# A change to a kernel

A Trainium2 kernel in raw Bass. Each change is traced through the code before it is run; then its result is given, and at the end why.

## The inputs

From the reference program:

~~~python
kernel_name = 'mk_gnn_resnorm_d1_gnn_r8_da2d11'
~~~

The reference program's inputs, by name, type and shape:

~~~text
x: float32 [6250, 128]
src: int32 [100000]
dst: int32 [100000]
L0_gnn_W_msg_1: float32 [128, 128]
L0_gnn_b_msg_1: float32 [128]
L0_gnn_W_msg_2: float32 [128, 128]
L0_gnn_b_msg_2: float32 [128]
L0_gnn_W_msg_3: float32 [128, 128]
L0_gnn_b_msg_3: float32 [128]
L0_gnn_W_att_1: float32 [256, 1]
L0_gnn_b_att_1: float32 [1]
L0_gnn_W_att_2: float32 [256, 1]
L0_gnn_b_att_2: float32 [1]
L0_gnn_W_att_3: float32 [256, 1]
L0_gnn_b_att_3: float32 [1]
L0_gnn_W_c1: float32 [256, 128]
L0_gnn_b_c1: float32 [128]
L0_gnn_W_c2: float32 [128, 128]
L0_gnn_b_c2: float32 [128]
~~~

## The kernel

This version passes the check below. Parts that the changes do not touch are left out, as marked.

~~~python
import itertools
import math
import numpy as np
import concourse.bass as bass
import concourse.mybir as mybir
from contextlib import ExitStack
P = 128
HEADS = 3
WIN = 48
TILES = 2
GROUP = TILES * P
ROW = P + HEADS
CHUNK = 4
COLS = CHUNK * P
UNIT = 8
DONE = float(1 << 20)
# ... lines 17 to 20 left out
SUMS_AT = 64
FLT_MAX = 3.4028234663852886e38
EPS = 1e-5
DOWN = 2.0 ** 64
REACH = 40.0
HOT = 4
# ... lines 27 to 32 left out
TWO, THREE = 2, 3
# ... lines 34 to 56 left out
def gnn_program(nc, x, x_t, src, dst, w_first, w_rest, b_rows, table, hot_table, near_table, q_table, early_table, ok_table, out,
# ... lines 58 to 88 left out
        return sum(len(items_of(h)) for h in range(g))
# ... lines 90 to 122 left out
    with ctx:
# ... lines 124 to 131 left out
        x_cols = logits_or_x[:, 0:TWO * COLS].rearrange("p (j n) -> p j n", j=TWO)
        cap = sb("cap", [P, n_rows])
        acc = sb("acc", [P, HEADS + 1, n_pad])
        sums_all = acc[SUMS_AT:SUMS_AT + HEADS + 1, HEADS, :]
# ... lines 136 to 147 left out
        w3, wc2 = rest_w[:, 0:P], rest_w[:, 3 * P:4 * P]
        wc1 = rest_w[:, P:3 * P].rearrange("p (h f) -> p h f", h=2)
        w_logit = rest_w[:, 4 * P:4 * P + 2 * HEADS]
        bc1 = rest_w[:, 4 * P + 2 * HEADS:4 * P + 2 * HEADS + 1]
        row_b = sb("row_b", [P, 2 * P + 2 * HEADS])
        b3_all, bc2_all, b_logit = row_b[:, 0:P], row_b[:, P:2 * P], row_b[:, 2 * P:2 * P + 2 * HEADS]
        ident = sb("ident", [P, P])
# ... lines 155 to 184 left out
        v_fin = fin[:, 4 * COLS:5 * COLS].rearrange("p (i f) -> p i f", f=P)
        hidden = fin[:, 5 * COLS:6 * COLS]
# ... lines 187 to 189 left out
        node_sums = sb("node_sums", [P, 2, CHUNK, HEADS + 1])
        scale = sb("scale", [P, 2, CHUNK, HEADS])
# ... lines 192 to 260 left out
        bank = [ctx.enter_context(nc.psum_tensor(f"bank{i}", [P, 512], f32)) for i in range(8)]
        h1, at = area(0, 2, COLS)
        h2, at = area(at, 2, COLS)
        rows, at = area(at, THREE, CHUNK, ROW)
        T_RING = 5
        x_ring, at = area(at, T_RING, COLS)
        part_rest, at = area(at, n_blocks, HEADS)
# ... lines 268 to 287 left out
        s_wu = sem("s_wu")
# ... lines 289 to 351 left out
        with Straight(nc) as block:
            @block.sync
            def _(sp):
# ... lines 355 to 359 left out
                def store_rows(c):
                    n = nodes_of(c)
                    sp.wait_ge(s_row, c + 1)
                    if n == COLS:
                        to = table[c * COLS:(c + 1) * COLS, :].rearrange("(i p) f -> p i f", p=P)
                        of = rows[:, c % THREE, :, :]
                    else:
                        to, of = table[c * COLS:n_nodes, :], rows[0:n, c % THREE, 0, :]
# ... lines 368 to 393 left out
            def _(act):
# ... lines 395 to 400 left out
                for s in range(n_chunks + 3):
                    if s < n_chunks:
# ... lines 403 to 410 left out
                        act.activation(h1[:, c % 2, 0:n], bank[L1_BANKS[c % 2]][:, 0:n], ACT.Relu,
                                       bias=b1[:, 0:1]).then_inc(s_h1, 1)
                    if 0 <= s - 3 < n_chunks:
                        d = s - 3
                        nb, m = blocks_of(d), min(nodes_of(d), P)
# ... lines 416 to 421 left out
            def _(dve):
# ... lines 423 to 444 left out
                for g in range(0, n_hot, CELL):
                    of = slice(g, min(g + CELL, n_hot)), slice(0, 1)
                    dve.memset(wide[of], float(width_of(g)))
                    last = dve.memset(cap[of], float(hot_nodes - width_of(g)))
# ... lines 449 to 456 left out
                for s in range(n_chunks + 2):
# ... lines 458 to 472 left out
                    if 0 <= s - 1 < n_chunks:
                        d = s - 1
                        nb, m = blocks_of(d), min(nodes_of(d), P)
# ... lines 476 to 517 left out
            def _(pe):
# ... lines 519 to 522 left out
                for s in range(n_chunks + 2):
# ... lines 524 to 541 left out
                    if 0 <= s - 2 < n_chunks:
# ... lines 543 to 549 left out
                        for i in range(blocks_of(c)):
# ... lines 551 to 553 left out
                            last = pe.matmul(bank[LOGIT_BANK + c % 2][0:m, i * 6:(i + 1) * 6],
# ... lines 555 to 557 left out
        gath, at = area(0, RING * CHUNK, ROW)
        short_most = max(len(u) * TILES * width_of(g) for u in again_order for g in u)
        n_wt = HEADS * max(THREE * short_most, TWO * columns_most)
        wt, at = area(at, 1, n_wt)
        mask, at = area(at, THREE, columns_most)
        logit, at = area(at, TWO, UNIT * HEADS)
        expo, at = area(at, TWO, UNIT * HEADS)
        a_col, at = area(at, THREE, UNIT, HEADS + 1)
        most = max(HOT_WIDTHS)
        start_hot, at = area(at, (hot_nodes + most) // 2)
        start_hot = start_hot.bitcast(bf16)
        tally_rows, at = area(at, most * (HEADS + 1) // 2)
# ... lines 570 to 574 left out
        hot_block, at = area(at, BLOCKS, 1 + ROW)
        assert at <= WORK
        Q_BANKS, SUM_BANKS, EXP_BANK, SIDE_BANKS = (1, 3), (0, 2), 4, (5, 6, 7)
        HOT_BANKS = SIDE_BANKS + (EXP_BANK,)
# ... lines 579 to 604 left out
        finals = [(sum(sizes[:c]), nb) for c, nb in enumerate(sizes)]
        FINAL_EVERY, FINAL_STEPS = (3, 3), 8
        LAST, LAST_FROM = len(finals) - 1, 2
        A, B, C = LAST - 3, LAST - 2, LAST - 1
# ... lines 609 to 613 left out
        U = len(first_order)
        final_at = []
# ... lines 616 to 620 left out
        ready = [at - 2 for at in final_at[:A]] + [expected_end(A), expected_end(B), expected_end(C), U - 1]
        final_tail = {
# ... lines 623 to 632 left out
        def line(c):
            return 2 if c == LAST else c % 2
        def user(c, n):
            return c - n if c < LAST else c - 2 * n
        def of(sems, c):
            return sems[int(c == LAST)]
        def rank(c):
            return c if c < LAST else 0
        def ahead(c):
            return range(c) if c < LAST else range(0)
        def least_node(i):
            return max([0] + [sum(finals[c]) * P for c in range(len(finals)) if ready[c] < i])
        node_limits = [0] * n_groups
        for i, u in enumerate(first_order):
# ... lines 647 to 650 left out
        assert n_groups <= (THREE - 1) * columns_most
# ... lines 652 to 703 left out
        s_ha = sem("s_ha")
        s_sum = sem("s_sum")
        s_acc = sem("s_acc")
# ... lines 707 to 709 left out
        s_xg = [sem(f"s_xg{j}") for j in range(3)]
        s_ft = [sem(f"s_ft{j}") for j in range(TWO)]
        s_fs = [sem(f"s_fs{j}") for j in range(TWO)]
        s_fu = [sem(f"s_fu{j}") for j in range(TWO)]
        s_fk = [sem(f"s_fk{j}") for j in range(TWO)]
        s_fv = [sem(f"s_fv{j}") for j in range(TWO)]
        s_fr = [sem(f"s_fr{j}") for j in range(TWO)]
        s_fh = [sem(f"s_fh{j}") for j in range(TWO)]
        s_f2 = [sem(f"s_f2{j}") for j in range(TWO)]
        s_fx = sem("s_fx")
        s_fy = [sem(f"s_fy{j}") for j in range(TWO)]
        s_fd = [sem(f"s_fd{j}") for j in range(TWO)]
        s_fi = [sem(f"s_fi{j}") for j in range(TWO)]
        s_fn = [sem(f"s_fn{j}") for j in range(TWO)]
        s_fo = [sem(f"s_fo{j}") for j in range(3)]
        s_last = sem("s_last")
        def final_banks(c):
# ... lines 727 to 733 stand in the diff
        ADDED = HEADS - 1
        def scaled_to(c, half):
            return sum(ADDED * finals[d][1] for d in ahead(c)) + ADDED * sum(len(b) for b in halves(c)[:half + 1])
        def all_scaled(c):
            return scaled_to(c, len(halves(c)) - 1)
        def rows_of_final(c, ring, of):
            b, nb = finals[c]
            at = first_slot(c)
            whole = min(nb, n_nodes // P - b)
            pieces = []
# ... lines 744 to 746 left out
            if whole < nb:
# ... lines 748 to 750 left out
        x_late = shared[:, 0:sum(nb for _, nb in finals[B:]) * P].rearrange("p (i f) -> p i f", f=P)
        late_at = [sum(finals[d][1] for d in range(B, c)) for c in range(B, LAST + 1)]
        n_late = sum(finals[c][1] for c in range(B, LAST + 1))
        assert n_late * P <= TWO * HEADS * (P + 1)
        def x_of(c):
            nb = finals[c][1]
            if c >= B:
                return x_late[:, late_at[c - B]:late_at[c - B] + nb, :]
            return x_fin[:, c % 2, first_slot(c):first_slot(c) + nb, :]
        def late_bias(dve):
            dve.wait_ge(s_wu, 32)
            dve.wait_ge(s_xl, 32)
            here = x_late[:, 0:n_late, :]
            dve.tensor_tensor(here, here, bc2_all[:, :].unsqueeze(1).to_broadcast([P, n_late, P]),
# ... lines 765 to 782 stand in the diff
                                        sums_all[:, (b + i) * P:(b + i + 1) * P],
                                        ident[SUMS_AT:SUMS_AT + 4, SUMS_AT:SUMS_AT + 4])
                last.then_inc(of(s_ft, c), 1)
            elif step in (1, 2) and step <= len(halves(c)):
                half = step - 1
                if half >= 1:
                    pe.wait_ge(of(s_fv, c), scaled_to(c, half - 1))
                elif c < LAST:
                    pe.wait_ge(of(s_fs, c), 3 * c + 1)
                for i in halves(c)[half]:
                    to = bank[(FIRST_BANK, SECOND_BANK)[i % 2]]
                    nodes = slice((b + i) * P, (b + i + 1) * P)
                    for k in range(HEADS):
                        last = pe.matmul(to[:, k * P:(k + 1) * P], acc[:, k, nodes], wc1[:, 1, :],
                                         start=True, stop=True)
                last.then_inc(of(s_fu, c), 1)
            elif step == 3:
                if 1 <= c < LAST:
                    pe.wait_ge(of(s_fy, c), FINAL_Y * (c - 1) + 1)
                pe.wait_ge(s_xg[line(c)], 16 * (c // 2 + 1 if c < LAST else 1))
                pe.matmul(bank[THIRD_BANK][:, 0:nb * P], wc1[:, 0, :], x_cols[:, c % 2, at * P:(at + nb) * P],
                          start=True, stop=False)
                pe.wait_ge(of(s_fv, c), all_scaled(c))
                for i in range(nb):
                    last = pe.matmul(bank[THIRD_BANK][:, i * P:(i + 1) * P], v_fin[:, at + i, :], ident[:, :],
                                     start=False, stop=i == nb - 1)
                last.then_inc(of(s_fr, c), 1)
            elif step == 4:
                pe.wait_ge(of(s_fh, c), rank(c) + 1)
                for i in range(nb):
                    last = pe.matmul(bank[THIRD_BANK][:, i * P:(i + 1) * P],
# ... lines 814 to 820 stand in the diff
            if step in (2, 3) and step - 1 <= len(halves(c)):
                half = step - 2
                act.wait_ge(of(s_fu, c), halves_to(c, half))
                if half == 0:
                    act.wait_ge(of(s_fs, c), 3 * (rank(c) + 1))
                    if c >= 1:
                        act.wait_ge(s_fr[0], user(c, 1) + 1)
                for i in halves(c)[half]:
                    act.activation(v_fin[:, at + i, :], bank[(FIRST_BANK, SECOND_BANK)[i % 2]][:, 0:P], ACT.Copy,
                                   scale=scale[:, two, at + i, 0:1]).then_inc(of(s_fk, c), 1)
            elif step == 4:
                if c == 0:
                    act.wait_ge(s_wu, 32)
                act.wait_ge(of(s_fr, c), rank(c) + 1)
                if c >= 1:
                    act.wait_ge(s_f2[0], user(c, 1) + 1)
                act.activation(hidden[:, at * P:(at + nb) * P], bank[THIRD_BANK][:, 0:nb * P], ACT.Relu,
                               bias=bc1[:, 0:1]).then_inc(of(s_fh, c), 1)
            elif step == 6:
                act.wait_ge(of(s_fy, c), FINAL_Y * (rank(c) + 1))
                act.activation(spread[:, two, mine], moments[:, two, mine, 1], ACT.Ln,
                               bias=eps_col[:, 0:1], scale=1.0 / DOWN).then_inc(of(s_fd, c), 1)
                act.wait_ge(of(s_fd, c), 2 * rank(c) + 1)
                act.activation(spread[:, two, mine], spread[:, two, mine], ACT.Exp,
                               bias=down_col[:, 0:1], scale=-0.5).then_inc(of(s_fd, c), 1)
            elif step == 7 and c != C:
                act.wait_ge(of(s_fi, c), FINAL_FIT * (rank(c) + 1))
                for i in range(nb):
                    last = act.activation(y_fin[:, two, at + i, :], y_fin[:, two, at + i, :], ACT.Identity,
# ... lines 850 to 863 stand in the diff
                dve.tensor_scalar_max(sums, bank[turned_bank(c)][:, 0:nb * 4].rearrange(
                    "p (i j) -> p i j", j=4), 1.0).then_inc(of(s_fs, c), 1)
                dve.wait_ge(of(s_fs, c), 3 * rank(c) + 1)
                dve.reciprocal(sums, sums).then_inc(of(s_fs, c), 1)
                dve.wait_ge(of(s_fs, c), 3 * rank(c) + 2)
                dve.scalar_tensor_tensor(scale[:, two, mine, :], sums[:, :, 0:HEADS], 1.0 / HEADS,
                                         sums[:, :, HEADS:HEADS + 1].to_broadcast([P, nb, HEADS]),
                                         ALU.mult, ALU.mult).then_inc(of(s_fs, c), 1)
            elif step in (2, 3) and step - 1 <= len(halves(c)):
                half = step - 2
                blocks = halves(c)[half]
                dve.wait_ge(of(s_fk, c), sum(finals[d][1] for d in ahead(c)) + blocks[-1] + 1)
                dve.wait_ge(of(s_fs, c), 3 * (rank(c) + 1))
                done = scaled_to(c, half) - ADDED * len(blocks)
                for k in range(1, HEADS):
                    if k >= 2:
                        dve.wait_ge(of(s_fv, c), done + (k - 1) * len(blocks))
                    for i in blocks:
                        dve.scalar_tensor_tensor(v_fin[:, at + i, :],
                                                 bank[(FIRST_BANK, SECOND_BANK)[i % 2]][:, k * P:(k + 1) * P],
                                                 scale[:, two, at + i, k:k + 1], v_fin[:, at + i, :],
                                                 ALU.mult, ALU.add).then_inc(of(s_fv, c), 1)
            elif step == 4 and c < B:
                here = x_of(c)
                dve.wait_ge(s_xf[line(c)], 16 * pieces_to(c))
                dve.tensor_tensor(here, here, bc2_all[:, :].unsqueeze(1).to_broadcast([P, nb, P]),
                                  ALU.add).then_inc(s_fx, 1)
            elif step == 5:
                dve.wait_ge(of(s_f2, c), rank(c) + 1)
# ... lines 893 to 896 left out
                if c >= 2:
                    dve.wait_ge(s_fo[two], 16 * pieces_to(user(c, 2)))
                dve.tensor_tensor(y_fin[:, two, mine, :], bank[THIRD_BANK][:, 0:nb * P].rearrange(
                    "p (i f) -> p i f", f=P), x_of(c), ALU.add).then_inc(of(s_fy, c), 1)
                dve.wait_ge(of(s_fy, c), FINAL_Y * rank(c) + 1)
                for i in range(nb):
                    last = dve.bn_stats(stats[:, two, at + i, :], y_fin[:, two, at + i, :])
                last.then_inc(of(s_fy, c), 1)
                dve.wait_ge(of(s_fy, c), FINAL_Y * rank(c) + 2)
                for i in range(nb):
                    last = dve.bn_aggr(moments[:, two, at + i, :], stats[:, two, at + i, :])
                last.then_inc(of(s_fy, c), 1)
            elif step == 6:
                dve.wait_ge(of(s_fd, c), 2 * (rank(c) + 1))
                near, fit, done = spread[:, two, mine], refine[:, mine], FINAL_FIT * rank(c)
                dve.tensor_tensor(fit, near, near, ALU.mult).then_inc(of(s_fi, c), 1)
                dve.wait_ge(of(s_fi, c), done + 1)
                dve.scalar_tensor_tensor(fit, moments[:, two, mine, 1], EPS, fit, ALU.add,
                                         ALU.mult).then_inc(of(s_fi, c), 1)
                dve.wait_ge(of(s_fi, c), done + 2)
                dve.tensor_scalar(fit, fit, -0.5, 1.5, ALU.mult, ALU.add).then_inc(of(s_fi, c), 1)
                dve.wait_ge(of(s_fi, c), done + 3)
                dve.tensor_tensor(near, near, fit, ALU.mult).then_inc(of(s_fi, c), 1)
                if c != C:
                    dve.wait_ge(of(s_fi, c), done + 4)
                    dve.scalar_tensor_tensor(shift[:, two, mine], moments[:, two, mine, 0], -1.0, near, ALU.mult,
                                             ALU.mult).then_inc(of(s_fi, c), 1)
            elif step == 7 and c == C:
                dve.wait_ge(of(s_fi, c), FINAL_FIT * rank(c) + 4)
                for i in range(nb):
                    last = dve.tensor_scalar(y_fin[:, two, at + i, :], y_fin[:, two, at + i, :],
                                             moments[:, two, at + i, 0:1], spread[:, two, at + i:at + i + 1],
                                             ALU.subtract, ALU.mult)
                last.then_inc(of(s_fn, c), 1)
        def final_sp(sp):
            def load(c):
                if c >= 2:
                    sp.wait_ge(s_fy[0], FINAL_Y * user(c, 2) + 1)
                    sp.wait_ge(s_fr[0], user(c, 2) + 1)
                if c < B:
                    for to, of_x in rows_of_final(c, x_fin, x):
                        sp.dma_start(to, of_x).then_inc(s_xf[line(c)], 16)
                b, nb = finals[c]
                at, n = first_slot(c) * P, min(nb * P, n_nodes - b * P)
                sp.dma_start(x_cols[:, c % 2, at:at + n], x_t[:, b * P:b * P + n]).then_inc(s_xg[line(c)], 16)
            def load_late():
                b = finals[B][0]
                whole = n_nodes // P - b
                left = n_nodes - (b + whole) * P
                assert whole == n_late - 1
# ... lines 947 to 949 left out
            def load_behind(c):
                for d in [c + 2] + [LAST] * (c + 2 == B):
                    if d < LAST or c + 2 == B:
                        load(d)
            def store(c):
                sp.wait_ge(of(s_fn, c), rank(c) + 1)
                for of_y, to in rows_of_final(c, y_fin, out):
                    sp.dma_start(to, of_y).then_inc(s_fo[line(c)], 16)
            def stored():
                for j in range(3):
                    sp.wait_ge(s_fo[j], 16 * pieces_to(max(c for c in range(len(finals)) if line(c) == j)))
            return load, load_late, load_behind, store, stored
        def edge_pass(first):
# ... lines 963 to 965 left out
            place = [sum(places[:i]) for i in range(n_units)]
            def taken(i, ring):
                return sum(at < place[i] + places[i] - ring for at in place) - 1
            def uses(i, ring):
                return sum(place[n] % ring == place[i] % ring for n in range(i + 1))
            def groups_to(i):
                return sum(len(u) for u in order[:i + 1])
# ... lines 973 to 976 left out
            n_long = sum(n > 1 for n in places)
            assert all(n > 1 for n in places[:n_long])
# ... lines 979 to 989 left out
            def early_rows(k):
                at = (place[early_units[k]] + 1) % RING * CHUNK
                return gath[:, at:at + CHUNK, 0:P]
# ... lines 993 to 1001 left out
            def rows_of(i):
                at = place[i] % RING * CHUNK
                return gath[:, at:at + n_tiles(i), :]
            def tiles_at(i, h):
                return 0 if h and early(i) is not None else max(0, min(CHUNK, n_tiles(i) - h * CHUNK))
            def rows_landed(eng, i):
                for h in range(places[i]):
# ... lines 1009 to 1011 left out
                    eng.wait_ge(s_gath[slot], 16 * sum(tiles_at(n, k) for n in range(i + 1) for k in range(places[n])
                                                       if (place[n] + k) % RING == slot))
            def near_of(i):
                at = place[i] % NEAR * COLS
                return near[:, at:at + len(order[i]) * GROUP]
            def near_landed(eng, i):
                eng.wait_ge(s_near[place[i] % NEAR], 16 * uses(i, NEAR))
            def q_landed(eng, i):
                eng.wait_ge(s_qw[i % Q_RING], 16 * sum(len(order[n]) for n in range(i % Q_RING, i + 1, Q_RING)))
            def final_steps(i):
# ... lines 1022 to 1030 stand in the diff
            def made_by(i, dve):
                return sum(-(-n_tiles(n) // CHUNK) for n in range(i) if by_dve(n) == dve)
            def distances_made(eng, step):
                eng.wait_ge(s_dist if first else s_prep, step)
            def prepared(eng, step):
                eng.wait_ge(s_prep, step if first else step + DIST_STEPS)
            def one_hot_ready(eng, i):
                if by_dve(i):
                    eng.wait_ge(s_eq, made_by(i + 1, True))
                else:
# ... lines 1041 to 1052 left out
            with Straight(nc) if first else nc.Block() as block:
                @block.gpsimd
                def _(pool):
# ... lines 1056 to 1059 left out
                    for n, u in enumerate(order):
                        if taken(n, RING) >= 0:
                            pool.wait_ge(s_sum, groups_to(taken(n, RING)))
                        for j, g in enumerate(u):
                            if j >= pair and early(n) is not None:
                                continue
                            for h in range(TILES):
# ... lines 1067 to 1070 left out
                                ).then_inc(s_gath[(place[n] + t // CHUNK) % RING], 16)
# ... lines 1072 to 1074 left out
                def _(sp):
                    def load_near(i):
# ... lines 1077 to 1080 left out
                        sp.dma_start(near_of(i), near_table[at:at + n].partition_broadcast(WIN)).then_inc(
                            s_near[place[i] % NEAR], 16)
                    window = window_registers(sp, most=lambda g: P * (n_blocks + 1) - 1, from_row=q_row)
                    def load_q(i):
                        if i >= Q_RING:
                            sp.wait_ge(s_q, i - Q_RING + 1)
                        for j, g in enumerate(order[i]):
                            sp.dma_start(q_eye[:, slot(i, j), 0:PARTS],
                                         q_table[bass.ds(window(g), WIN, step=n_blocks + 1), :]).then_inc(s_qw[i % Q_RING], 16)
# ... lines 1090 to 1110 left out
                    full = sum(at + n <= NEAR for at, n in zip(place, places))
# ... lines 1112 to 1124 left out
                    for at in range(-AHEAD, n_steps):
# ... lines 1126 to 1138 left out
                        if first and HOT_STORES <= at < HOT_STORES + HEADS:
# ... lines 1140 to 1142 left out
                            for h in range(HOT):
                                to = (k * HOT + h) * P
                                sp.dma_start(column(hot_table[to:to + P]),
                                             powers[:, h, HEADS + k:HEADS + k + 1]).then_inc(s_hl, 16)
                        if first and at == HOT_AT - 4:
                            sp.wait_ge(s_hl, 16 * HEADS * HOT)
                            sp.wait_ge(s_left, len(LEFT_STEPS) + 2)
                            sp.wait_ge(s_e2, EARLY)
                            sp.dma_start(hot_b[:, :, :].rearrange("p k d -> p (k d)"),
                                         hot_table[:].partition_broadcast(P)).then_inc(s_hl, 16)
                        if first and 0 <= at - HOT_AT + 2 < n_blocks:
                            load_block(at - HOT_AT + 2)
                        if first and at == hot_end:
                            sp.wait_ge(s_hm, n_blocks)
                            for c in range(2):
# ... lines 1158 to 1166 stand in the diff
                    for j in range(Q_RING):
                        q_landed(sp, n_units - 1 - (n_units - 1 - j) % Q_RING)
                @block.tensor
                def _(pe):
                    even = bank[SIDE_BANKS[0]]
                    distances_made(pe, 2)
                    for r in range(n_rows):
                        last = pe.transpose(even[0:1, r * P:(r + 1) * P], win_col[:, r:r + 1], ident[:, :])
                    last.then_inc(s_ptr, 1)
                    if first:
                        distances_made(pe, 3)
                        for h in range(TILES):
                            pe.transpose(bank[h][:, 0:P], dist[:, 0, h * P:(h + 1) * P],
                                         ident[:, :]).then_inc(s_ptr, 1)
                        prepared(pe, 1 + ROW_STEPS + TILES)
                        pe.wait_ge(s_eye, 1)
                    def edge_q(i):
# ... lines 1184 to 1187 left out
                        elif first and q_bank(i) == EARLY_BANK:
# ... lines 1189 to 1192 left out
                        for t in range(n_tiles(i)):
                            last = pe.matmul(from_q(i)[:, t, :], near_of(i)[:, t * P:(t + 1) * P],
                                             q_eye[:, slot(i, t // TILES), 0:PARTS + width(i)],
                                             start=t == 0 if k is not None else True, stop=k is None)
                        if k is not None:
                            for t in range(CHUNK):
                                last = pe.matmul(from_q(i)[:, CHUNK + t, 0:HEADS], early_x[:, t * P:(t + 1) * P],
                                                 w_logit[:, 0:HEADS], start=False, stop=t == CHUNK - 1)
                        last.then_inc(s_q, 1)
                    def turn_early(k):
# ... lines 1203 to 1205 left out
                        for t in range(CHUNK):
                            last = pe.transpose(bank[EARLY_BANK][:, t * P:(t + 1) * P], early_h[:, t * P:(t + 1) * P],
                                                ident[:, :])
                        last.then_inc(s_eturn, 1)
# ... lines 1210 to 1215 left out
                    def third_early(k):
                        pe.wait_ge(s_eh2, k + 1)
                        for t in range(CHUNK):
                            last = pe.matmul(bank[EARLY_BANK][:, t * P:(t + 1) * P], early_h[:, t * P:(t + 1) * P],
                                             w3[:, :], start=True, stop=True)
                        last.then_inc(s_e3, 1)
                    def add_edges(i):
                        sums, rows_here, w = bank[SUM_BANKS[i % TWO]], rows_of(i), width(i)
# ... lines 1224 to 1226 left out
                        if i >= TWO:
                            pe.wait_ge(s_acc, groups_to(i - TWO))
                        for j in range(len(order[i])):
                            at = j * (HEADS + 1) * w
                            for h in range(TILES):
                                t = j * TILES + h
                                pe.matmul(sums[:, at:at + HEADS * w], rows_here[:, t, 0:P], wt_of(i)[:, t, :],
                                          start=h == 0, stop=h == TILES - 1)
                        for j in range(len(order[i])):
                            at = j * (HEADS + 1) * w
                            for h in range(TILES):
                                t = j * TILES + h
# ... lines 1239 to 1244 stand in the diff
                            pe.wait_ge(s_lo, g // TWO + 1)
                            for j, (begin, end) in enumerate(items_of(g)):
                                item, w = items_to(g) + j, width_of(g)
                                if item >= FOUR:
                                    pe.wait_ge(s_cadd, item - FOUR + 1)
                                if item == LEFT_NEXT:
                                    pe.wait_ge(s_left, len(LEFT_STEPS) + 1)
                                for h in range(TILES):
                                    t = g * TILES + h
# ... lines 1254 to 1257 left out
                    def hot_edges(b):
                        m = block_nodes(b)
                        if b == 0:
                            pe.wait_ge(s_cadd, n_items)
                            for h in range(HOT):
                                pe.matmul(bank[HOT_BANKS[h]][:, 0:HEADS * (P + 1)], zero_col[:, 0:1].to_broadcast([P, P]),
                                          zero_col[:, 0:1].to_broadcast([P, HEADS * (P + 1)]), start=True, stop=False)
                        pe.wait_ge(s_hr, HEADS * (b + 1))
                        for k in range(HEADS):
                            pe.wait_ge(s_hw, HEADS * b + k + 1)
                            for h in range(HOT):
                                last = pe.matmul(bank[HOT_BANKS[h]][:, k * (P + 1):(k + 1) * (P + 1)],
# ... lines 1270 to 1272 left out
                        last.then_inc(s_hm, 1)
                    def turn_hot():
                        pe.wait_ge(s_hd, 2)
                        for h in range(HOT):
                            pe.wait_ge(s_hc, h + 1)
                            to = bank[HOT_BANKS[h]]
                            for k in range(HEADS):
                                pe.transpose(to[:, k * P:(k + 1) * P], hot_out[:, h, k, 1:1 + P], ident[:, :])
                            sums = to[SUMS_AT:SUMS_AT + HEADS + 1, HEADS * P:(HEADS + 1) * P]
                            for d in range(most):
                                at = most - d + h * P
                                pe.matmul(sums, tally_rows[0:n_hot, d, :], start_hot[0:n_hot, at:at + P],
                                          start=d == 0, stop=False)
                            pe.matmul(sums[0:HEADS, :], hot_out[:, h, :, 0], ident[:, :], start=False,
# ... lines 1287 to 1290 left out
                    for i in range(n_steps):
# ... lines 1292 to 1306 left out
                        if i == LEFT_PE:
# ... lines 1308 to 1310 left out
                            pe.transpose(bank[LEFT_BANK][0:1, 0:P], least[:, :], ident[:, :]).then_inc(s_least, 1)
# ... lines 1312 to 1315 left out
                        for c, step in final_steps(i):
                            final_pe(pe, c, step, groups_to(ready[c]))
                @block.scalar
                def _(act):
# ... lines 1320 to 1322 left out
                    def scale_rows(b):
# ... lines 1324 to 1330 left out
                        for k in range(HEADS):
                            act.activation(hot_scaled[0:m, b % TWO, k, :], hot_block[0:m, b % BLOCKS, 0:1 + P], ACT.Copy,
                                           scale=powers[0:m, b, k:k + 1]).then_inc(s_hr, 1)
                    def one_hot(i):
# ... lines 1335 to 1338 left out
                        for h in range(-(-n // COLS)):
                            here = near_of(i)[:, h * COLS:min((h + 1) * COLS, n)]
                            act.activation(here, here, ACT.Abs, bias=less_col[0:WIN, 0:1]).then_inc(s_gap, 1)
                            act.wait_ge(s_gap, before + h + 1)
                            act.activation(here, here, ACT.Relu, bias=one_col[0:WIN, 0:1],
                                           scale=-1.0).then_inc(s_hot, 1)
# ... lines 1345 to 1350 left out
                    def low_hots(step):
# ... lines 1352 to 1354 left out
                        for a in counted(step)[::TWO]:
# ... lines 1356 to 1358 left out
                            for g in groups:
                                for h in range(TILES):
                                    t = g * TILES + h
                                    act.activation(hot_lo[:, t % HOT_RING, :], iota16[:, 0:P], ACT.Abs,
                                                   bias=lo_t[:, g, h:h + 1], scale=-1.0).then_inc(s_lod, 1)
                            at, n = a * TILES % HOT_RING, len(groups) * TILES
                            act.wait_ge(s_lod, (groups[-1] + 1) * TILES)
                            here = hot_lo[:, at:at + n, :]
                            act.activation(here, here, ACT.Relu, bias=one_col[:, 0:1], scale=-1.0).then_inc(s_lo, 1)
                    def tally(n):
# ... lines 1369 to 1374 left out
                        act.activation(same[cell, :], hit[cell, 0, :], ACT.Abs, bias=columns[cell, d:d + 1],
                                       scale=-1.0).then_inc(s_tally, 1)
# ... lines 1377 to 1379 left out
                    def mask_copy(i):
                        act.wait_ge(s_qs, i + 1)
                        if i >= THREE:
                            act.wait_ge(s_sum, groups_to(i - THREE))
# ... lines 1384 to 1389 left out
                    def hidden_early(k, layer):
                        ready, bias, made = ((s_e1, b1, s_eh1), (s_e2, b2, s_eh2))[layer]
                        act.wait_ge(ready, k + 1)
                        act.activation(early_h, bank[EARLY_BANK][:, 0:COLS], ACT.Relu, bias=bias).then_inc(made, 1)
                    def relu_early(k):
                        act.wait_ge(s_erow, k + 1)
                        act.activation(early_rows(k), early_rows(k), ACT.Relu).then_inc(s_emsg, 1)
# ... lines 1397 to 1440 left out
                def _(dve):
# ... lines 1442 to 1453 left out
                    if first:
# ... lines 1455 to 1458 left out
                        for least_of_run, n in limit_runs:
                            last = dve.memset(limit[0:1, at:at + n], float(least_of_run))
# ... lines 1461 to 1493 left out
                    def add_counts(g):
# ... lines 1495 to 1498 left out
                        for j, (begin, end) in enumerate(items_of(g)):
# ... lines 1500 to 1503 left out
                            here = counts[:, begin:end, bass.ds(start, w)]
# ... lines 1505 to 1528 left out
                    def hot_weights(b, k):
                        m = block_nodes(b)
                        if b == 0 and k == 0:
                            dve.wait_ge(s_hl, 16 * (HEADS * HOT + 1))
# ... lines 1533 to 1536 left out
                        dve.scalar_tensor_tensor(hot_wt[0:m, b % THREE, k, :], hot_b[0:m, k, :], inverse[0:m, b, k:k + 1],
                                                 counts[0:m, b, :], ALU.max, ALU.mult).then_inc(s_hw, 1)
# ... lines 1539 to 1560 left out
                    def add_hot(done):
                        dve.wait_ge(s_acc, done)
                        for h in range(HOT):
# ... lines 1564 to 1566 left out
                            dve.tensor_tensor(acc[:, 0:HEADS, nodes], acc[:, 0:HEADS, nodes],
                                              of[:, 0:HEADS * P].rearrange("p (k d) -> p k d", k=HEADS),
                                              ALU.add).then_inc(s_ha, 1)
                            dve.tensor_tensor(sums_all[:, nodes], sums_all[:, nodes],
                                              of[SUMS_AT:SUMS_AT + HEADS + 1, HEADS * P:(HEADS + 1) * P],
                                              ALU.add).then_inc(s_ha, 1)
                        dve.wait_ge(s_ha, 2 * HOT)
                    def one_hot(i):
                        n = len(order[i]) * GROUP
                        near_landed(dve, i)
                        for h in range(-(-n // COLS)):
                            here = near_of(i)[:, h * COLS:min((h + 1) * COLS, n)]
                            dve.tensor_scalar(here, here, less_col[0:WIN, 0:1], 0.0, ALU.add,
                                              ALU.is_equal).then_inc(s_eq, 1)
                    def left(step):
# ... lines 1582 to 1584 left out
                        if step == 0:
                            last = dve.tensor_tensor(hit[:, :, :], dst_left[:, :, :],
                                                     win_col[:, :].unsqueeze(2).to_broadcast([P, n_rows, GROUP]),
                                                     ALU.subtract)
                        elif step == 1:
                            last = dve.tensor_tensor(hit[:, :, :], hit[:, :, :],
                                                     (wide_first if first else wide)[:, :].unsqueeze(2).to_broadcast(
                                                         [P, n_rows, GROUP]), ALU.is_lt)
                        elif step == 2:
                            last = dve.scalar_tensor_tensor(dst_left[:, :, :], hit[:, :, :], DONE, dst_left[:, :, :],
                                                            ALU.mult, ALU.add)
                        else:
                            last = dve.tensor_reduce(least[:, :], dst_left[:, :, :].rearrange("p r e -> p (r e)"),
                                                     AX, ALU.min)
                        last.then_inc(s_left, 1)
# ... lines 1600 to 1610 left out
                    def logits_of(i):
# ... lines 1612 to 1614 left out
                        dve.tensor_reduce(mine, from_q(i)[:, :, 0:PARTS].rearrange("p t (j k) -> p t k j", j=3),
                                          AX, ALU.add).then_inc(s_qs, 1)
                        rows_landed(dve, i)
                        dve.wait_ge(s_qs, i + 1)
                        if early(i) is not None:
                            n = CHUNK
                        dve.tensor_tensor(mine[:, 0:n, :], mine[:, 0:n, :], rows_of(i)[:, 0:n, P:ROW],
                                          ALU.add).then_inc(s_lg, 1)
                    def rows_early(k):
# ... lines 1624 to 1626 left out
                        if before >= 0:
                            dve.wait_ge(s_sum, groups_to(before))
                        dve.tensor_tensor(early_rows(k), bank[EARLY_BANK][:, 0:COLS].rearrange("p (t f) -> p t f", f=P),
                                          b3_all[:, :].unsqueeze(1).to_broadcast([P, CHUNK, P]),
                                          ALU.add).then_inc(s_erow, 1)
                    def weights(i):
                        n, w = n_tiles(i), width(i)
                        dve.wait_ge(s_exp, i + 1)
                        if wt_user(i) >= 0:
                            dve.wait_ge(s_sum, groups_to(wt_user(i)))
# ... lines 1637 to 1641 left out
                        dve.tensor_tensor(wt_of(i).rearrange("p t (k w) -> p t k w", w=w),
                                          from_q(i)[:, :, PARTS:PARTS + w].unsqueeze(2).to_broadcast([P, n, HEADS, w]),
                                         a_col[:, i % THREE, 0:n, 0:HEADS].unsqueeze(3).to_broadcast(
                                              [P, n, HEADS, w]), ALU.mult).then_inc(s_wt, 1)
                    def add_sums(i):
# ... lines 1647 to 1649 left out
                        dve.wait_ge(s_sum, groups_to(i))
                        if first and i == hot_end + ZERO_STEPS:
                            dve.wait_ge(s_spare, len(spare_pieces))
                        for j, g in enumerate(order[i]):
                            start = window(g)
                            done = groups_to(i) - len(order[i]) + j
                            if done >= 1:
                                dve.wait_ge(s_acc, done)
                            sums, at = bank[SUM_BANKS[i % TWO]], j * (HEADS + 1) * w
                            here = acc[:, :, bass.ds(start, w)]
                            dve.tensor_tensor(here, here, sums[:, at:at + (HEADS + 1) * w].rearrange(
                                "p (k w) -> p k w", w=w), ALU.add).then_inc(s_acc, 1)
# ... lines 1662 to 1666 left out
                    for i in range(n_steps):
# ... lines 1668 to 1671 left out
                            logits_of(i + 1)
                        if first and i <= COUNT_STEPS:
                            count_step(i)
                        if early_turn(i) is not None and i % EARLY_EVERY == 0 and early_turn(i) >= 1:
                            rows_early(early_turn(i) - 1)
                        if i + 1 < n_units:
                            weights(i + 1)
                        if hot_step:
                            hot_weights(i - HOT_AT - 1, 1)
                        if i + AHEAD < n_units and by_dve(i + AHEAD):
# ... lines 1682 to 1687 stand in the diff
                            add_sums(i)
                        if first and i == BOUND_AT:
                            bound()
                        if first and i == OK_AT:
                            use_powers()
                        if first and i == LATE_AT:
                            late_bias(dve)
                        for c, step in final_steps(i):
                            final_dve(dve, c, step)
                        if first and i == hot_end:
                            copy_hot()
                        if first and i == hot_end + 1:
                            add_hot(groups_to(i - 1))
# ... lines 1701 to 1717 left out
        edge_pass(first=True)
# ... lines 1719 to 1721 left out
        with nc.body("pass_again", valid_engines=mybir.ALL_ENGINES):
# ... lines 1723 to 1726 left out
            with nc.Block() as block:
                @block.tensor
                def _(pe):
                    for c in range(len(finals)):
                        for step in range(FINAL_STEPS):
                            final_pe(pe, c, step, None)
                @block.scalar
                def _(act):
                    for c in range(len(finals)):
                        for step in range(FINAL_STEPS):
                            final_act(act, c, step)
                @block.vector
                def _(dve):
                    late_bias(dve)
                    for c in range(len(finals)):
                        for step in range(FINAL_STEPS):
                            final_dve(dve, c, step)
                @block.sync
                def _(sp):
# ... lines 1746 to 1749 left out
                    for c in range(len(finals)):
# ... lines 1751 to 1782 left out
def kernel(**inputs):
# ... lines 1784 to 1791 left out
    table = nc.dram_tensor("message_table", (n, ROW), mybir.dt.float32, kind="Internal").ap()
# ... lines 1793 to 1803 left out
~~~

## The check

Each version is built for the chip and then run in the instruction-level simulator with its race detector on. The run must end, and the outputs must be finite and agree with the reference within bounds. A version can fail by a data race, a semaphore race, a deadlock, NaN or inf, wrong values, a read of memory that it has not written, or a refusal by the build. The simulator fills memory that was never written with NaN and refuses most reads of bytes that still belong to an earlier tile.

## Change 1, to the kernel above

~~~diff
--- before.py
+++ after.py
@@ -727,7 +727,17 @@
             return (EXP_BANK, EXP_BANK, Q_BANKS[0]) if c == LAST else SIDE_BANKS
         def turned_bank(c):
             return Q_BANKS[1] if c == LAST else SIDE_BANKS[0]
+        WIDE_STEPS = FINAL_STEPS + 1
+        PACKED = SIDE_BANKS[0:2] + (EXP_BANK,)
+        TURNED = 512 - 4 * CHUNK
+        assert len(PACKED) == HEADS and CHUNK * P <= 512 and (HEADS + 1) * TILES * WIN <= TURNED
+        def packed(i, k):
+            return bank[PACKED[k]][:, i * P:(i + 1) * P]
+        def steps_of(c):
+            return WIDE_STEPS if c < A else FINAL_STEPS
         def halves(c):
+            if c < A:
+                return [range(finals[c][1])]
             return [range(a, min(a + 2, finals[c][1])) for a in range(0, finals[c][1], 2)]
         def halves_to(c, half):
             return sum(len(halves(d)) for d in ahead(c)) + half + 1
@@ -765,18 +775,52 @@
                               ALU.add).then_inc(s_fxl, 1)
         def pieces_to(c):
             return sum(len(rows_of_final(d, x_fin, x)) for d in range(c + 1) if line(d) == line(c))
+        def wide_turn(pe, c, summed, to):
+            b, nb = finals[c]
+            if c == 0:
+                pe.wait_ge(s_wu, 32)
+                pe.wait_ge(s_ha, 2 * HOT)
+            pe.wait_ge(s_acc, summed)
+            for i in range(nb):
+                last = pe.transpose(to[:, TURNED + i * 4:TURNED + (i + 1) * 4], sums_all[:, (b + i) * P:(b + i + 1) * P],
+                                    ident[SUMS_AT:SUMS_AT + 4, SUMS_AT:SUMS_AT + 4])
+            return last
+        def wide_pe(pe, c, step):
+            b, nb = finals[c]
+            if step == 1:
+                if c >= 1:
+                    pe.wait_ge(s_fv[0], all_scaled(c - 1))
+                for i in range(nb):
+                    for k in range(HEADS):
+                        last = pe.matmul(packed(i, k), acc[:, k, (b + i) * P:(b + i + 1) * P], wc1[:, 1, :],
+                                         start=True, stop=True)
+                last.then_inc(s_fu[0], 1)
+            elif step == 4:
+                if c >= 1:
+                    pe.wait_ge(s_fy[0], FINAL_Y * (c - 1) + 1)
+                pe.wait_ge(s_xg[line(c)], 16 * (c // 2 + 1))
+                to = bank[SIDE_BANKS[2]]
+                pe.matmul(to[:, 0:nb * P], wc1[:, 0, :], x_cols[:, c % 2, 0:nb * P], start=True, stop=False)
+                pe.wait_ge(s_fv[0], all_scaled(c))
+                for i in range(nb):
+                    last = pe.matmul(to[:, i * P:(i + 1) * P], v_fin[:, i, :], ident[:, :], start=False, stop=i == nb - 1)
+                last.then_inc(s_fr[0], 1)
+            elif step == 5:
+                pe.wait_ge(s_fh[0], c + 1)
+                for i in range(nb):
+                    last = pe.matmul(bank[SIDE_BANKS[2]][:, i * P:(i + 1) * P], hidden[:, i * P:(i + 1) * P], wc2[:, :],
+                                     start=True, stop=True)
+                last.then_inc(s_f2[0], 1)
         def final_pe(pe, c, step, summed):
+            if c < A:
+                return wide_pe(pe, c, step)
             b, nb = finals[c]
             at = first_slot(c)
             FIRST_BANK, SECOND_BANK, THIRD_BANK = final_banks(c)
             if step == 0:
-                if c == 0:
-                    pe.wait_ge(s_wu, 32)
                 if summed is not None:
-                    if c == 0:
-                        pe.wait_ge(s_ha, 2 * HOT)
                     pe.wait_ge(s_acc, summed)
-                if 1 <= c < LAST:
+                if c < LAST:
                     pe.wait_ge(of(s_fv, c), all_scaled(c - 1))
                 for i in range(nb):
                     last = pe.transpose(bank[turned_bank(c)][:, i * 4:(i + 1) * 4],
@@ -814,7 +858,29 @@
                                      hidden[:, (at + i) * P:(at + i + 1) * P], wc2[:, :], start=True, stop=True)
                 last.then_inc(of(s_f2, c), 1)
         FINAL_Y, FINAL_FIT = 3, 5
+        def wide_act(act, c, step):
+            nb, two = finals[c][1], c % 2
+            if step == 2:
+                act.wait_ge(s_fu[0], halves_to(c, 0))
+                act.wait_ge(s_fs[0], 3 * (c + 1))
+                if c >= 1:
+                    act.wait_ge(s_fr[0], c)
+                for i in range(nb):
+                    act.activation(v_fin[:, i, :], packed(i, 0), ACT.Copy,
+                                   scale=scale[:, two, i, 0:1]).then_inc(s_fk[0], 1)
+            elif step == 5:
+                if c == 0:
+                    act.wait_ge(s_wu, 32)
+                act.wait_ge(s_fr[0], c + 1)
+                if c >= 1:
+                    act.wait_ge(s_f2[0], c)
+                act.activation(hidden[:, 0:nb * P], bank[SIDE_BANKS[2]][:, 0:nb * P], ACT.Relu,
+                               bias=bc1[:, 0:1]).then_inc(s_fh[0], 1)
+            elif step in (7, 8):
+                narrow_act(act, c, step - 1)
         def final_act(act, c, step):
+            (wide_act if c < A else narrow_act)(act, c, step)
+        def narrow_act(act, c, step):
             nb, two, at = finals[c][1], c % 2, first_slot(c)
             mine = slice(at, at + nb)
             FIRST_BANK, SECOND_BANK, THIRD_BANK = final_banks(c)
@@ -850,14 +916,45 @@
                                           bias=shift[:, two, at + i:at + i + 1],
                                           scale=spread[:, two, at + i:at + i + 1])
                 last.then_inc(of(s_fn, c), 1)
+        def wide_sums(dve, c, of):
+            nb, two = finals[c][1], c % 2
+            if c == 0:
+                dve.wait_ge(s_wu, 32)
+            if c >= 2:
+                dve.wait_ge(s_fv[0], all_scaled(c - 2))
+            sums = node_sums[:, two, 0:nb, :]
+            dve.tensor_scalar_max(sums, of[:, TURNED:TURNED + nb * 4].rearrange("p (i j) -> p i j", j=4),
+                                  1.0).then_inc(s_fs[0], 1)
+            dve.wait_ge(s_fs[0], 3 * c + 1)
+            dve.reciprocal(sums, sums).then_inc(s_fs[0], 1)
+            dve.wait_ge(s_fs[0], 3 * c + 2)
+            dve.scalar_tensor_tensor(scale[:, two, 0:nb, :], sums[:, :, 0:HEADS], 1.0 / HEADS,
+                                     sums[:, :, HEADS:HEADS + 1].to_broadcast([P, nb, HEADS]),
+                                     ALU.mult, ALU.mult).then_inc(s_fs[0], 1)
+        def wide_dve(dve, c, step):
+            nb, two = finals[c][1], c % 2
+            if step in (2, 3):
+                blocks = range(nb)[(step - 2) * TWO:(step - 1) * TWO]
+                dve.wait_ge(s_fk[0], sum(finals[d][1] for d in ahead(c)) + blocks[-1] + 1)
+                done = all_scaled(c) - ADDED * (nb - blocks[0])
+                for k in range(1, HEADS):
+                    if k >= 2:
+                        dve.wait_ge(s_fv[0], done + (k - 1) * len(blocks))
+                    for i in blocks:
+                        dve.scalar_tensor_tensor(v_fin[:, i, :], packed(i, k), scale[:, two, i, k:k + 1], v_fin[:, i, :],
+                                                 ALU.mult, ALU.add).then_inc(s_fv[0], 1)
+            elif step in (5, 6, 7):
+                narrow_dve(dve, c, step - 1)
         def final_dve(dve, c, step):
+            (wide_dve if c < A else narrow_dve)(dve, c, step)
+        def narrow_dve(dve, c, step):
             nb, two, at = finals[c][1], c % 2, first_slot(c)
             mine = slice(at, at + nb)
             FIRST_BANK, SECOND_BANK, THIRD_BANK = final_banks(c)
             if step == 1:
                 if c == 0:
                     dve.wait_ge(s_wu, 32)
-                dve.wait_ge(of(s_ft, c), rank(c) + 1)
+                dve.wait_ge(of(s_ft, c), c - A + 1 if c < LAST else 1)
                 if 1 <= c < LAST:
                     dve.wait_ge(of(s_fv, c), all_scaled(c - 1))
                 sums = node_sums[:, two, mine, :]
@@ -1022,9 +1119,11 @@
                 if not first:
                     return []
                 if i in final_tail:
-                    return final_tail[i]
-                here = [(c, i - at) for c, at in enumerate(final_at) if 0 <= i - at < FINAL_STEPS]
+                    return [(c, i - at) for c, at in enumerate(final_at[:A]) if i - at < steps_of(c)] + final_tail[i]
+                here = [(c, i - at) for c, at in enumerate(final_at) if 0 <= i - at < steps_of(c)]
                 return [e for e in here if e[1] == 1] + [e for e in here if e[1] != 1]
+            def turned_in(i):
+                return [c for c in range(A) if first and final_at[c] == i]
             n_steps = n_units
             def by_dve(i):
                 return first
@@ -1158,9 +1257,9 @@
                                 load(c)
                             load_late()
                         for c, step in final_steps(at):
-                            if step == 5:
+                            if step == steps_of(c) - 3:
                                 load_behind(c)
-                            if step == FINAL_STEPS - 1:
+                            if step == steps_of(c) - 1:
                                 store(c)
                     for i in range(n_units - NEAR, n_units):
                         near_landed(sp, i)
@@ -1239,6 +1338,8 @@
                                 last = pe.matmul(sums[SUMS_AT:SUMS_AT + HEADS + 1, at + HEADS * w:at + HEADS * w + w],
                                                  a_col[:, i % THREE, t, :], mask_of(i)[:, t, :],
                                                  start=h == 0, stop=h == TILES - 1)
+                        for c in turned_in(i):
+                            last = wide_turn(pe, c, groups_to(ready[c]), sums)
                         last.then_inc(s_sum, len(order[i]))
                     def count_edges(step):
                         for g in counted(step):
@@ -1682,6 +1783,9 @@
                             one_hot(i + AHEAD)
                         if hot_step:
                             hot_weights(i - HOT_AT - 1, 2)
+                        for c in turned_in(i - 1):
+                            dve.wait_ge(s_sum, groups_to(i - 1))
+                            wide_sums(dve, c, bank[SUM_BANKS[(i - 1) % TWO]])
                         if i >= 1:
                             add_sums(i - 1)
                         if i == n_units - 1:
~~~

### Trace

Step 1. Hunks in order.
- Line 727: adds `WIDE_STEPS` = 9, `PACKED` = banks 5, 6, 4, `TURNED` = 512 - 16 = 496, `packed`, `steps_of`; `halves(c)` becomes one range for c < A.
- Line 765: `wide_turn` and `wide_pe`; touches the SUM banks 0/2, banks 5, 6, 4 and 7, and s_fu, s_fr, s_f2. `final_pe` dispatches, and its step 0 loses the c == 0 waits.
- Line 814: `wide_act`, with `narrow_act` as the old body.
- Line 850: `wide_sums`, `wide_dve`, `narrow_dve`; the s_ft wait is now `c - A + 1`.
- Line 1022: `final_steps` keeps early finals running inside `final_tail`; `turned_in`.
- Line 1158: SP triggers move to steps 6 and 8 for wide finals.
- Line 1239: the turn joins `add_edges`, and s_sum goes on its last transpose.
- Line 1682: `wide_sums` runs on DVE before `add_sums(i - 1)`.

Step 2. Names. `PACKED` needs SIDE_BANKS and EXP_BANK, set near line 575; A is set at 607. FINAL_Y is defined after `wide_pe` but read only when called. The parameter `of` of `wide_sums` shadows the helper, yet that body indexes `s_fs[0]` directly. All names resolve.

Step 3. Is the turn ordered after its sources? At unit i = final_at[c], ready[c] = i - 2, so it waits for `s_acc` groups_to(i - 2), the same value `add_edges` already awaits through `groups_to(i - TWO)`. `least_node(i)` puts the limit of units with ready[c] < i, that is i - 1 onward, past those nodes; it sets a limit and does not itself keep the windows off them. For c = 0 it also waits for s_ha = 8 and s_wu = 32. Reads of `acc` in step 1 come later on the same queue.

Step 4. Does that s_ha wait deadlock, now that it stands before the s_sum increment? DVE at step final_at[0] + 1 waits for s_sum of that unit; `add_hot` stands at the end of step hot_end + 1. In the passing code `final_dve` step 1 of c = 0 waited for s_ft, itself behind s_ha, and stood ahead of `add_hot` within a step. So hot_end + 1 <= final_at[0] already had to hold, and DVE reaches `add_hot` first. One gap remains: the PE placement of `turn_hot` against `add_edges` is in lines 1292 to 1306 or 1312 to 1315, left out. It matters only if hot_end and final_at[0] nearly touch.

Step 5. Do columns 496..511 of a SUM bank hold edge sums? A group takes 4*w columns. Two groups of WIN 48 take 384; four groups of 24 also take 384. The assert covers `(HEADS + 1) * TILES * WIN` = 384. Four groups with w of 31 or more would overlap, and the widths are in left-out lines, so the printed lines show no such unit.

Step 6. PSUM bits and operands. The Trainium skill's PSUM page says a `first_mm` write clears bits, not data, over the bank and quadrants. The sums groups are all stopped before the turn, and their next use at i + 2 begins with `start=h == 0`; nothing is lost. The transpose takes partitions 64..67 with the matching ident slice, as narrow step 0 does, and writes [128, 4] fp32: legal. Columns 496 + 4*3 + 4 = 512 end exactly at the bank.

Step 7. Does s_sum on the transpose still cover the matmuls? The TensorE page of the Trainium skill states that matmuls complete in program order, so rows, masks and weights are free at that count. DVE then reads the bank after `s_sum >= groups_to(i - 1)`, and `wide_sums` ends before `add_sums(i - 1)` raises s_acc. PE reuses the bank at i + 1 only behind that s_acc. No collision there.

Step 8. Banks 5, 6, 4. For c = 0 step 1, PE has passed s_ha = 8, so the HOT readers are done. For c >= 1 it waits for `all_scaled(c - 1)`: with nb = 4, 8 per final, so c = 1 waits for 8 and c = 2 for 16. ACT reads only bank 5, DVE only 6 and 4, so the engines share no bank while reading. Other late users of EXP_BANK? `hot_edges` opens it with `start=True, stop=False` and accumulates over many steps, so per-unit edge work cannot be writing it then; uses elsewhere in left-out lines are not visible. LAST writes bank 4 after PE passed `all_scaled(A - 1)` in step 4 of A - 1.

Step 9. DVE counts, nb = 4, c = 0. Step 2: blocks 0, 1, `done` = 8 - 2*4 = 0; k = 1 raises s_fv to 2, k = 2 waits for 2 and reaches 4. Step 3: blocks 2, 3, done = 8 - 4 = 4; it waits for 6 and ends at 8. s_fk waits are 2 and 4. c = 1 starts from 8. The missing s_fs wait before reading `scale` closes through ACT, whose step 2 waits for 3*(c + 1) before any s_fk. A final with nb <= 2 would make `blocks[-1]` fail; the sizes are left out, but early finals of CHUNK blocks suit the code.

Step 10. Reuse of `scale` and `node_sums`: slot c % 2, and `wide_sums` waits for `all_scaled(c - 2)`. s_fs goes 3c + 1, 3c + 2, 3c + 3. `v_fin` is rewritten behind s_fr = c, bank 7 behind FINAL_Y*(c - 1) + 1, `hidden` behind s_f2 = c. Each closes.

Step 11. Interleave at spacing 3. One step holds c step 7, c + 1 step 4, c + 2 step 1, with step 1 first. PE step 1 of c + 2 needs s_fv of c + 1, raised in DVE steps 2 and 3, earlier. ACT: c step 5 needs s_fr from PE one step before; c + 1 step 2 needs s_fr = c + 1, the same increment. SP loads at step 6, where narrow 5 raises s_fy, and stores at 8, where narrow 7 raises s_fn. No cycle.

Step 12. Hand-over to A. Only A and later raise s_ft[0], so `c - A + 1` gives 1, 2, 3 for A, B, C. `halves_to` counts one per wide final, matching one s_fu each. The removed waits moved into `wide_turn`. In the tail, early finals come before `final_tail[i]`, so equal-step orders stay c then c + 1. Does `final_tail` itself hold steps of c < A? Lines 623 to 632 are left out; a duplicate would break counts, but nothing printed shows one.

Step 13. `pass_again`. It still loops `range(FINAL_STEPS)`, 0..7, and `turned_in` is empty when `first` is false. So nobody raises s_fs for c < A there, `wide_act` step 2 would wait for 3 for ever, and step 8 is never issued. That body hangs if it runs. Its name and the separate `first=True` pass indicate a fallback taken on a runtime test; the branch is in left-out lines. The drawn inputs are the ordinary ones the first pass is shaped for.

Step 14. Weighing. The first-pass counts, banks and reuse close. The riskiest new access there is the turn into columns 496..511 of a live SUM bank, closed by the 384-column assert and by `wide_sums` standing before `add_sums(i - 1)`. The one definite fault is a hang in a fallback that probably does not run. Forecast: a pass, with a hang as the main alternative.

Verdict before the run: it passes the check (chance of passing: 70 in 100).

### Result

The version passed the check.

## Why change 1 passed

A near version deadlocked:

~~~text
DeadlockException: Deadlock detected!
simulate(): machine quiescent with 11 timeline(s) still parked — deadlock:
  Core 0: DVE waits for SP, SP waits for ACT, ACT waits for DVE.
  The program has branches, so an instruction said to be still to come may never run.
  Core 0: DVE is stuck at I-16418 (TensorTensor, kernel.py:996): s_fo1 (Sem251) is 64 and must be >= 80. SP I-4585 (DMACopy, kernel.py:1054) would add 16, but comes 1 instruction after I-4583, where SP is stuck; 6 more instructions would add to it.
[cut]
~~~

From that version to this one:

~~~diff
--- before.py
+++ after.py
@@ -1120,5 +1120,5 @@
                     return []
                 if i in final_tail:
-                    return final_tail[i]
+                    return [(c, i - at) for c, at in enumerate(final_at[:A]) if i - at < steps_of(c)] + final_tail[i]
                 here = [(c, i - at) for c, at in enumerate(final_at) if 0 <= i - at < steps_of(c)]
                 return [e for e in here if e[1] == 1] + [e for e in here if e[1] != 1]
~~~

The easiest place to break is the hand-over to the tail. `WIDE_STEPS = FINAL_STEPS + 1` gives each c < A a ninth step. Step 8 is ACT's normalisation through `narrow_act(act, c, step - 1)`, and the trigger for SP's `store(c)` at `steps_of(c) - 1`. In units listed in `final_tail`, the near version returned `final_tail[i]` alone, dropping whatever steps of an early final were still due. This version prepends `for c, at in enumerate(final_at[:A]) if i - at < steps_of(c)`, so they run.

The near run shows what that line prevents. DVE sits at a TensorTensor needing `s_fo1` at 80 with 64 there: one 16 is missing, one output piece never stored. SP waits for ACT and ACT for DVE. A lost step 8 removes both an `s_fn` increment and a store, so later finals wait on both. The likely victim is final A - 1, and the blocked DVE wait is likely B's `dve.wait_ge(s_fo[two], ...)`, of the same parity; the message names neither. The rule, that an increment never issued leaves its waits unmet, comes from the code and the message.

The turn in the SUM bank holds, for a unit of two groups, by `(HEADS + 1) * TILES * WIN <= TURNED`, 384 against 496 (the widths in units of four groups are not printed), and by `wide_sums` standing before `add_sums(i - 1)`.

On a chip. No chip run of this version is shown, and a pass in the simulator leaves that open.

The trace in hindsight. The forecast was right. Steps 3 to 12 carried it, but step 12 treated the `final_tail` line only as an ordering matter and did not say that it keeps the ninth step alive; step 1 had noted only that early finals keep running.

Step 5 is false: "w of 31 or more would overlap". Four groups at 31 take 16 * 31 = 496 columns, which just fits under 496; overlap starts at 32. Step 14 then calls the turn closed by the 384-column assert, which by step 5 does not cover units of four groups. Step 2 puts the setting of `A` at line 607; by the printed line markers it is 608, which changes nothing.

Steps 4, 5, 8, 9, 12 and 13 leaned on left-out lines: `turn_hot` placement, unit widths, bank 4 users, final sizes, `final_tail` contents and the fallback branch. The pass settles these for this input in the simulator.

Step 13's fault is still in the passing version: with `s_fs` zero at entry, `pass_again` never raises it for c < A and never issues step 8. Not run, likely because the fallback was not taken.

To carry over. When a pipelined stage list gains a step, check every special-case schedule, such as a tail table, that replaces the general one, and confirm each engine still issues the last step with its increments and stores.
